# A change to a kernel

A Trainium2 kernel in raw Bass. Each change is traced through the code before it is run; then its result is given, and at the end why.

## The inputs

The reference program's inputs, by name, type and shape:

~~~text
L0_attn_X: float32 [2, 1024, 128]
L0_attn_Wq: float32 [8, 8]
L0_attn_Wk: float32 [8, 8]
L0_attn_Wv: float32 [8, 8]
L0_attn_Wo: float32 [128, 128]
L0_attn_bo: float32 [128]
L0_ffn_w_gate: float32 [128, 8]
L0_ffn_b_gate: float32 [8]
L0_ffn_W1: float32 [8, 128, 512]
L0_ffn_b1: float32 [8, 512]
L0_ffn_W2: float32 [8, 512, 128]
L0_ffn_b2: float32 [8, 128]
L1_attn_W_attn: float32 [128, 384]
L1_attn_b_attn: float32 [384]
L1_attn_W_proj: float32 [128, 128]
L1_attn_b_proj: float32 [128]
L1_attn_bias_table: float32 [32, 16]
L1_ffn_W_gate: float32 [128, 8]
L1_ffn_b_gate: float32 [8]
L1_ffn_W1: float32 [8, 128, 128]
L1_ffn_b1: float32 [8, 128]
L1_ffn_W2: float32 [8, 128, 128]
L1_ffn_b2: float32 [8, 128]
L2_attn_Wq: float32 [128, 128]
L2_attn_bq: float32 [128]
L2_attn_Wk: float32 [128, 128]
L2_attn_bk: float32 [128]
L2_attn_Wv: float32 [128, 128]
L2_attn_bv: float32 [128]
L2_attn_Wo: float32 [128, 128]
L2_attn_bo: float32 [128]
L2_ffn_w_gate: float32 [352, 128]
L2_ffn_w_up: float32 [352, 128]
L2_ffn_w_down: float32 [128, 352]
L3_attn_ln_w: float32 [128]
L3_attn_ln_b: float32 [128]
L3_attn_Wh: float32 [128, 512]
L3_attn_bh: float32 [512]
L3_attn_Wqk: float32 [128, 128]
L3_attn_bqk: float32 [128]
L3_attn_qk_w: float32 [4, 128]
L3_attn_qk_b: float32 [4, 128]
L3_attn_rel_table: float32 [32]
L3_attn_Wout: float32 [256, 128]
L3_attn_bout: float32 [128]
L3_ffn_attn_mask: bool [512, 512]
L3_ffn_Wg: float32 [128, 16]
L3_ffn_Wq: float32 [16, 128, 64]
L3_ffn_bq: float32 [16, 64]
L3_ffn_Wkv: float32 [16, 128, 128]
L3_ffn_bkv: float32 [16, 128]
L3_ffn_Wo: float32 [16, 64, 128]
L3_ffn_bo: float32 [128]
L3_ffn_ln_g: float32 [128]
L3_ffn_ln_b: float32 [128]
~~~

## The kernel

This version passes the check below. Parts that the changes do not touch are left out, as marked.

~~~python
from contextlib import ExitStack
import numpy as np
import concourse.bass as bass
from concourse import mybir
F32 = mybir.dt.float32
BF16 = mybir.dt.bfloat16
I32 = mybir.dt.int32
ALU = mybir.AluOpType
ACT = mybir.ActivationFunctionType
AX = mybir.AxisListType
P = 128
BATCH = 2
# ... lines 13 to 16 left out
HEADS = 16
# ... lines 18 to 26 left out
QUAD = 4
NQUAD = BATCH * HEADS // QUAD
# ... lines 29 to 33 left out
HALF = P // 2
REACH = 112
NEARBY = HALF + REACH
# ... lines 37 to 45 left out
EARLY = [34, 39, 44, 49, 64]
class Order:
# ... lines 48 to 52 left out
    def settle(self):
        if self.base is None:
# ... lines 55 to 69 left out
def front_phase(nc, S, name, layer, xn, loads=None):
    with nc.cleanup_on_exit(), ExitStack() as ctx:
# ... lines 72 to 75 left out
        first = loads is not None
# ... lines 77 to 104 left out
        def _(pe):
# ... lines 106 to 109 left out
            for c in range(CHUNKS + 1):
# ... lines 111 to 118 left out
                if k < 0:
                    continue
# ... lines 121 to 149 left out
        def _(act):
# ... lines 151 to 160 left out
            def middle(j):
# ... lines 162 to 166 left out
            for c in range(CHUNKS + 1):
# ... lines 168 to 171 left out
                if k < 0:
                    continue
                for side in range(2):
# ... lines 175 to 181 left out
                    if j >= 1:
                        middle(j - 1)
            middle(2 * CHUNKS - 1)
# ... lines 185 to 190 left out
        def _(dve):
            own = Order(nc, ctx, dve, f"{name}_dve")
            nc.vector.memset(eps[:], LN_EPS).then_inc(eps_set, 1)
            if first:
                for i in range(2):
                    own.done(nc.vector.memset(S.wfp[352 - 2 * P:P, (3 * i + 2) * P:(3 * i + 3) * P], 0.0))
                for q in range(6, NQUAD + 1):
# ... lines 198 to 322 left out
def router(S):
    at = 6 * P
    place = {}
    for n, cols in (("pick", NT * EXPERTS), ("rank", NT * EXPERTS), ("count", EXPERTS), ("blocks", EXPERTS), ("end", EXPERTS),
# ... lines 327 to 342 left out
def load_first_pass(eng, S, causal, q, pr, jj):
# ... lines 344 to 347 left out
    if causal:
        dmas.append(eng.dma_start(S.bias_a[64 * jj:64 * (jj + 1), buf, pr, :], S.hankel(q * QUAD + (2 * pr + jj), PARTS)))
    return dmas
def unit_columns(unit, causal):
    return (512 * unit[2], min(512 * (unit[2] + 1), (unit[1] + 1) * P)) if causal else (0, SEQ)
def first_pass_starts(uses, groups, lows, causal):
    n = len(uses)
    cost = [0.3 if type(u) is str else 0.2 + np.ptp(unit_columns(u, causal)) / 1000 for u in uses]
    total = sum(cost)
    before = np.cumsum([0] + cost * 3) / total
    width = np.array([512 - lo for lo in lows])
    begun = np.concatenate([[0], np.cumsum(width) / width.sum()])
    second = [h for h, kt in groups].index(1)
    rows = LATENCY[causal]
    ahead = max(before[uses.index("turn") + 1] + rows, before[n + uses.index("late") + 1] + rows - begun[second])
# ... lines 363 to 383 left out
def attention_phase(nc, S, name, causal, loads=(), weights=None, sort=False):
    HTILES = BT // 2
    units = [(pr, qt, k, jj) for h in range(2) for pr in range(2) for qt in range(HTILES * h, HTILES * (h + 1))
             for k in range(1 + h if causal else 1) for jj in range(2)]
    uses = units[:2] + ["late"] + units[2:18] + ["turn"] + units[18:]
    USES = len(uses)
    LATE, TURN = uses.index("late"), uses.index("turn")
    NM, WIDE = (4, 512) if causal else (2, SEQ)
    groups = [(h, kt) for h in range(2) for kt in range(4 * h + 4 if causal else BT)]
    lows = [max(kt * P - 512 * h, 0) if causal else 0 for h, kt in groups]
    starts = first_pass_starts(uses, groups, lows, causal)
    G = len(groups)
    opening = EARLY + starts[len(EARLY):] if causal else starts
# ... lines 397 to 399 left out
    layer = 1 if causal else 0
    tiles_from = NQUAD * USES + 1
    tile_every = (starts[0] - (tiles_from - NQUAD * USES)) // BT
    A_DMA, B_DMA = (96, 176) if causal else (64, 112)
    AROWS, BROWS = (ROWS + BT, SROWS + BT) if causal else (ROWS, SROWS)
    COLS = HALF if causal else P
    assert G % 2 == 0 and starts[0] < USES + LATE
    with nc.cleanup_on_exit(), ExitStack() as ctx:
# ... lines 408 to 410 left out
        if causal:
# ... lines 412 to 416 left out
        if weights is not None:
# ... lines 418 to 438 left out
        if sort:
            E = EXPERTS
            R = router(S)
# ... lines 442 to 464 left out
        def _(sp):
            def load_a(q, pr):
                for jj in range(2):
                    for dma in load_first_pass(sp, S, causal, q, pr, jj):
                        dma.then_inc(a_loaded[pr], 16)
            def load_b(q, buf):
# ... lines 471 to 478 left out
                if causal:
# ... lines 480 to 499 left out
            ahead = causal
# ... lines 501 to 508 left out
            for q in range(NQUAD):
                if q:
                    sp.wait_ge(m_empty, NM + q * USES + (LATE + 1))
# ... lines 512 to 522 left out
                sp.wait_ge(m_empty, NM + q * USES + (TURN + 1))
# ... lines 524 to 527 left out
                if q + 1 == NQUAD:
# ... lines 529 to 536 left out
            sp.wait_ge(m_empty, NM + NQUAD * USES + 1)
            load_rows(NQUAD - 1, 1)
            if sort:
# ... lines 540 to 547 left out
        def _(pool):
# ... lines 549 to 556 left out
            def add_bias():
                if sort:
# ... lines 559 to 562 left out
            def reach(q, use):
                pool.wait_ge(m_full, q * USES + use)
# ... lines 565 to 574 left out
            def slots():
                order = Order(nc, ctx, pool, f"{name}_slots")
                over_t = lambda a: a.unsqueeze(1).to_broadcast([P, NT, E])
                count, blocks, end, first, rank = (R[n] for n in ("count", "blocks", "end", "first", "rank"))
                order.step(nc.gpsimd.tensor_scalar(count, count, MAGIC, None, ALU.add))
                order.step(nc.gpsimd.tensor_scalar(blocks, count, MAGIC, None, ALU.subtract))
                order.step(nc.gpsimd.tensor_copy(end, blocks))
                for e in range(1, E):
                    order.step(nc.gpsimd.tensor_tensor(end[:, e:e + 1], end[:, e - 1:e], blocks[:, e:e + 1], ALU.add))
                nc.gpsimd.tensor_tensor(first, end, blocks, ALU.subtract).then_inc(ends_ready, 1)
# ... lines 585 to 592 left out
            def load_sorted(first, end):
                pool.dma_start(S.sorted[:, first:end, :], S.sorted_dram.rearrange("(b p) c -> p b c", p=P)[:, first:end, :]
# ... lines 595 to 614 left out
            if not sort:
                add_bias()
                for q in range(NQUAD - 1):
# ... lines 618 to 665 left out
            pool.wait_ge(sums_loaded, 16 * (NQUAD - 1))
            pool.wait_ge(rows_moved, 16 * QUAD * (NQUAD - 3))
        @block.tensor
        def _(pe):
            def transpose_maxima(n, units_done, quads_done, h):
                pe.wait_ge(m_empty, max(NM + units_done, n + 1))
                if quads_done and causal:
# ... lines 673 to 675 left out
            def a_use(q, use):
                bank = (q * USES + use) % NM
                if q == 0 and use == LATE:
                    return
                if uses[use] in ("late", "turn"):
                    late = uses[use] == "late"
                    transpose_maxima(q * USES + use, q * USES + (use - 2), q if late else 0, 1 if late else 0)
                    yield
                    return
                pr, qt, k, jj = uses[use]
                if (qt, jj) == (0, 0):
                    if q:
                        pe.wait_ge(a_loaded[pr], A_DMA * q)
                    else:
                        pe.wait_ge(S.first_loaded[pr], A_DMA)
                pe.wait_ge(m_empty, q * USES + (use + 1))
                left, right = unit_columns(uses[use], causal)
                rows, mine = slice(64 * jj, 64 * jj + AROWS), slice(64 * jj, 64 * (jj + 1))
                turn = S.anti[mine, 64 * (1 - jj):64 * (2 - jj)]
                for lo in range(left, right, 512):
                    hi = min(lo + 512, right)
                    at = [qt * P + COLS * c for c in range(P // COLS)]
                    near = [(max(n - REACH, lo), min(n + HALF, hi)) if causal else (0, 0) for n in at]
                    for c, (first, end) in enumerate(near):
                        last = nc.tensor.matmul(mbank[COLS * c:COLS * (c + 1), bank, lo - left:hi - left],
                                                S.a_still[rows, q % 2, pr, at[c]:at[c] + COLS],
                                                S.a_moving[rows, q % 2, pr, lo:hi],
                                                start=True, stop=first >= end)
                    yield
                    for c, (first, end) in enumerate(near):
                        if first < end:
                            shift = REACH - at[c]
                            last = nc.tensor.matmul(mbank[COLS * c:COLS * (c + 1), bank, first - left:end - left], turn,
                                                    bias_a[mine, q % 2, pr, first + shift:end + shift], start=False, stop=True)
                    yield
                last.then_inc(m_full, 2 if (q, use) == (0, LATE - 1) else 1)
            def scores(q, g, j, buf):
                h, kt = groups[g]
                s = g * QUAD + j
                pr, jj = j // 2, j % 2
                if kt == 0:
                    pe.wait_ge(rows_loaded[h], q * 64 + 64)
                step = q * STEPS + s
                pe.wait_ge(p_full, step + (NE if s == 0 and (STEPS - 1) % NE == 0 else 1))
                lo = lows[g]
                rows, mine = slice(64 * jj, 64 * jj + BROWS), slice(64 * jj, 64 * (jj + 1))
                turn = S.anti[mine, 64 * (1 - jj):64 * (2 - jj)]
                near = causal and kt >= 4 * h - 1
                for c in range(P // COLS):
                    at = kt * P + COLS * c
                    last = nc.tensor.matmul(ebank[COLS * c:COLS * (c + 1), s % NE, lo:512],
                                            S.b_still[rows, buf, pr, at:at + COLS], S.b_moving[rows, buf, h, pr, lo:512],
                                            start=True, stop=not near)
                yield
                for part in range(PARTS if near else 0):
                    for c in range(2):
                        at = kt * P + HALF * c - 512 * h
                        first, end = max(at, 0), min(at + NEARBY, 512)
                        if first < end:
                            last = nc.tensor.matmul(ebank[HALF * c:HALF * (c + 1), s % NE, first:end], turn,
                                                    bias_b[mine, buf, pr, part, first - at:end - at],
                                                    start=False, stop=part == PARTS - 1)
                    yield
                last.then_inc(e_full, 1)
            def values(q, g, buf):
                h, kt = groups[g]
                if kt == 0:
                    pe.wait_ge(acc_empty, q * 2 + (h + 1))
                pe.wait_ge(p_full, q * STEPS + (g * QUAD + QUAD + NE))
                lo = lows[g]
                for j in range(QUAD):
                    last = nc.tensor.matmul(acc[32 * j:32 * (j + 1), lo:512], slot_v[:, buf, j, kt, :],
                                            probs[:, g % 2, j, lo:512], start=kt == 0,
                                            stop=g + 1 == G or groups[g + 1][0] != h)
                last.then_inc(p_empty, 1)
            def issue(*steps):
                steps = list(steps)
                while steps:
                    steps = [s for s in steps if next(s, True) is None]
            def turn(q):
                buf = q % 2
                pe.wait_ge(b_loaded[buf], q // 2 * B_DMA + B_DMA)
                for g in range(G):
# ... lines 759 to 764 stand in the diff
                        issue(scores(q, g, 2, buf))
                        previous(q, g)
                        issue(scores(q, g, 3, buf))
                        issue(first_pass(middle, end))
                    else:
                        issue(scores(q, g, 0, buf))
                        issue(scores(q, g, 1, buf))
                        issue(first_pass(n, middle))
                        issue(scores(q, g, 2, buf))
                        previous(q, g)
                        issue(scores(q, g, 3, buf))
                        issue(first_pass(middle, end))
            def previous(q, g):
                if g:
# ... lines 779 to 787 stand in the diff
                    elif n >= tiles_from and (n - tiles_from) % tile_every == 0 and (n - tiles_from) // tile_every < BT:
                        projected((n - tiles_from) // tile_every)
                        yield
            def projected(t):
                n = tiles_from + t
                pe.wait_ge(m_empty, NQUAD * USES + max(t + 2, NM + 1))
                pe.wait_ge(divided, 1)
                project_tile(nc, S, layer, t, mbank[:, n % NM, 0:P]).then_inc(m_full, 1)
            def bias_rows(side):
                if side == 0:
                    pe.wait_ge(table_loaded, 32)
                    pe.wait_ge(rel_filled, 1)
                to = ebank[0:HEADS, NE - 1, 0:W] if side else acc[0:HEADS, 0:W]
                nc.tensor.matmul(to, rel, table[:, side * W:(side + 1) * W], start=True, stop=True).then_inc(rows_full, 1)
            pe.sem_inc(p_empty, 2)
            pe.wait_ge(zeroed, 1)
            if sort:
# ... lines 805 to 811 stand in the diff
        @block.scalar
        def _(act):
            nc.scalar.preload_act_table(ACT.Exp)
            for k in range(CHUNKS // BATCH):
                for side in range(2):
                    for dma in store_split(act, S, k, side, OTHERS):
                        dma.then_inc(S.stored[k], 16)
            if sort:
                act.wait_ge(rows_full, 1)
                nc.scalar.copy(brow, acc[0:HEADS, 0:W]).then_inc(acc_empty, 1)
                act.sem_inc(p_full, NE - 1)
                act.wait_ge(rows_full, 2)
                nc.scalar.copy(bparts[:, 3, :], ebank[0:HEADS, NE - 1, 0:W]).then_inc(p_full, 1)
            else:
                act.sem_inc(p_full, NE)
                act.sem_inc(acc_empty, 1)
            act.wait_ge(m_empty, NM + (TURN + 1))
            for dma in load_maxima(act, 0, 0, 1):
                dma.then_inc(rows_loaded[0], 16)
            def copy_out(n):
                q, h = divmod(n, 2)
                end = max(g for g in range(G) if groups[g][0] == h)
                act.wait_ge(p_empty, q * G + (end + 3))
                nc.scalar.copy(S.vo[:, q, 512 * h:512 * (h + 1)], acc[:]).then_inc(acc_empty, 1)
            for q in range(NQUAD):
                for g, (h, kt) in enumerate(groups):
                    act.wait_ge(p_empty, q * G + (g + 1))
                    for j in range(QUAD):
                        s = g * QUAD + j
                        act.wait_ge(e_full, q * STEPS + (s + 1))
                        if kt == 0 and j == 3 and q + h:
                            copy_out(2 * q + h - 1)
                        nc.scalar.activation(probs[:, g % 2, j, lows[g]:512], ebank[:, s % NE, lows[g]:512],
                                             ACT.Exp).then_inc(p_full, 1)
            copy_out(2 * NQUAD - 1)
        @block.vector
        def _(dve):
            dve.sem_inc(m_empty, NM)
            nc.vector.memset(negmax[:], 0.0).then_inc(zeroed, 1)
            if sort:
                nc.vector.memset(rel[BUCKETS:BUCKETS + 1, :], 1.0).then_inc(rel_filled, 1)
            dve.wait_ge(zeroed, 1)
            def split(index, number, loads, bank, h):
                dve.wait_ge(m_full, index)
                if loads is not None:
                    dve.wait_ge(rows_loaded[h], loads)
                src = mbank[0:2 * BT, bank, 0:P]
                nc.vector.tensor_copy(mparts[:, h, 0, :], src).then_inc(part_ready, 1)
                dve.wait_ge(part_ready, number)
                nc.vector.tensor_tensor(mparts[:, h, 1, :], src, mparts[:, h, 0, :],
                                        ALU.subtract).then_inc(m_empty, 1)
            def invert():
                dve.wait_ge(sums_loaded, 16 * BQ)
                nc.vector.reciprocal(inverse[:], S.sums[:]).then_inc(inverted, 1)
            def quad(q, loaded, earlier):
                for use, what in enumerate(uses):
                    if use == TURN + 3 and q == BQ + 2:
                        invert()
                    index = q * USES + (use + 1)
                    if what == "late":
                        if q:
                            split(index, q * 2, q * 64 - 64 if earlier else None, (index - 1) % NM, 1)
                    elif what == "turn":
                        split(index, q * 2 + 1, q * 64 if loaded else None, (index - 1) % NM, 0)
                    else:
                        pr, qt, k, jj = what
                        dve.wait_ge(m_full, index)
                        at = jj * BT + pr * HTILES + qt % HTILES
                        to = negmax2 if k else negmax[:, qt // HTILES, :]
                        left, right = unit_columns(what, causal)
                        nc.vector.tensor_reduce(to[:, at:at + 1], mbank[:, (index - 1) % NM, 0:right - left],
                                                AX.X, ALU.max, negate=True
                                                ).then_inc(m_empty, 2 if (q, use) == (0, LATE - 1) else 1)
                if causal:
                    dve.wait_ge(m_empty, NM + (q + 1) * USES)
                    nc.vector.tensor_tensor(negmax[:, 1, :], negmax[:, 1, :], negmax2[:], ALU.min
                                            ).then_inc(combined, 1)
            for q in range(NQUAD):
                quad(q, q >= 1, q >= 2)
            split(NQUAD * USES + 1, NQUAD * 2, NQUAD * 64 - 64, NQUAD * USES % NM, 1)
            if sort:
# ... lines 893 to 895 left out
                order.step(nc.vector.tensor_tensor(R["past"], numbers.unsqueeze(2).to_broadcast([P, NB, E]),
                                                   R["end"].unsqueeze(1).to_broadcast([P, NB, E]), ALU.is_ge))
# ... lines 898 to 921 left out
            if weights is not None:
# ... lines 923 to 938 left out
            def add_tiles(first, end):
                for t in range(first, end):
# ... lines 941 to 946 left out
            if weights is not None:
# ... lines 948 to 954 left out
            dve.wait_ge(m_empty, NM + NQUAD * USES + 1 + BT)
# ... lines 956 to 958 left out
def experts_and_projection(nc, S, name):
    BETWEEN = [9, 12, 15, 18]
    YB = 6
    with nc.cleanup_on_exit(), ExitStack() as ctx:
# ... lines 963 to 973 left out
        bank = lambda n, k: ctx.enter_context(nc.psum_tensor(f"{name}_{n}", [P, k, 512], F32))
        tp, hp, yp = bank("tp", 1), bank("hp", 2), bank("yp", 1)
        pr = bank("pr", 2)
        (turned, x_ready, h_full, h_done, y_full, raw_ready, y_ready, tokens_ready, summed, w_ready,
         sums_loaded, rows_moved, inverted, inverse_stored, inverses_loaded, divided, product, added) = (
            sem(n) for n in ("turned", "x_ready", "h_full", "h_done", "y_full", "raw_ready", "y_ready",
                             "tokens_ready", "summed", "w_ready", "sums_loaded", "rows_moved", "inverted", "inverse_stored",
                             "inverses_loaded", "divided", "product", "added"))
# ... lines 982 to 988 left out
        def _(pe):
# ... lines 990 to 1012 left out
            def project(i):
# ... lines 1014 to 1017 left out
                project_tile(nc, S, 0, BT + i, pr[:, i % 2, 0:P]).then_inc(product, 1)
# ... lines 1019 to 1047 left out
        def _(dve):
# ... lines 1049 to 1060 left out
            def project(i):
                dve.wait_ge(product, i + 1)
# ... lines 1063 to 1109 left out
        def _(sp):
            gather_sums(sp, S, NQUAD - 1).then_inc(sums_loaded, 16)
            for dma in gather_rows(sp, S, NQUAD - 1):
# ... lines 1113 to 1127 left out
def moe_phase(nc, S, name, w1, b1, w2, b2):
# ... lines 1129 to 1135 left out
    with nc.cleanup_on_exit(), ExitStack() as ctx:
# ... lines 1137 to 1149 left out
        sums_loaded, rows_moved, inverted, inverse_stored, inverses_loaded, divided, product, projected = (
            sem(n) for n in ("sums_loaded", "rows_moved", "inverted", "inverse_stored", "inverses_loaded", "divided", "product",
# ... lines 1152 to 1171 left out
        def _(pe):
# ... lines 1173 to 1196 left out
            def project(k):
# ... lines 1198 to 1203 left out
                last.then_inc(product, 1)
# ... lines 1205 to 1215 left out
        def _(act):
            for i, (c, e) in enumerate(pairs):
# ... lines 1218 to 1222 left out
                if c == 0:
                    continue
# ... lines 1225 to 1257 left out
        def _(sp):
            gather_sums(sp, S, NQUAD - 1).then_inc(sums_loaded, 16)
            for dma in gather_rows(sp, S, NQUAD - 1):
# ... lines 1261 to 1272 left out
        def _(dve):
# ... lines 1274 to 1317 left out
            for i, (c, e) in enumerate(pairs):
# ... lines 1319 to 1329 left out
                if i in PROJECT:
                    k = PROJECT.index(i)
                    part = S.x[:, BT + CT * k:BT + CT * (k + 1), :]
                    dve.wait_ge(product, k + 1)
# ... lines 1334 to 1353 left out
def fp4_steps(nc, own, src, out, blocks, tmp):
# ... lines 1355 to 1360 left out
    own.step(V.tensor_reduce(big, wide(src), AX.X, ALU.max, apply_absolute_value=True))
# ... lines 1362 to 1368 left out
    if out is None:
# ... lines 1370 to 1373 left out
def second_phase(nc, S, name):
    F = 352
    FC = [(0, P), (P, P), (2 * P, F - 2 * P)]
    G = 2
    NG = NT // G
    W = CT * P
    HALF = NT * P // 2
    with nc.cleanup_on_exit(), ExitStack() as ctx:
# ... lines 1382 to 1417 left out
        bank = lambda n, b: ctx.enter_context(nc.psum_tensor(f"{name}_{n}", [P, b, 512], F32))
# ... lines 1419 to 1421 left out
        (eps_set, ones_set, var_ready, std_ready, xn_ready, tp_full, tp_empty, q_full, q_expo, q_relu, q_ready, k_full,
         z_ready, k_expo, k_relu, k_ready, v_full, v_ready, kv_full, kv_taken, state_ready, biased, xu_ready, xq_ready,
         o_full, den_ready, r_ready, y_ready, y_turned, y_copied, product, moved, lifted, x_left,
         gu, siluted, h_ready, rounded, hq_ready, h_turned, h_copied, down, added) = (
            sem(n) for n in (
# ... lines 1427 to 1429 left out
                "r_ready", "y_ready", "y_turned", "y_copied", "product", "moved", "lifted", "x_left", "gate_up", "silu", "h_ready",
# ... lines 1431 to 1438 left out
        def _(pe):
# ... lines 1440 to 1513 left out
            def project_y(g):
# ... lines 1515 to 1520 left out
                last.then_inc(product, 1)
# ... lines 1522 to 1585 left out
        def _(act):
# ... lines 1587 to 1614 left out
            def take_y(g):
                act.wait_ge(y_turned, g + 1)
                if g >= 2:
                    act.wait_ge(product, g - 1)
# ... lines 1619 to 1685 left out
        def _(dve):
# ... lines 1687 to 1759 left out
            def move(g):
                dve.wait_ge(product, g + 1)
# ... lines 1762 to 1815 left out
            def measure(first, end):
                dve.wait_ge(added, end)
                for t in range(first, end):
                    own.done(V.bn_stats(stats[:, t, :], S.x[:, t, :]))
                own.settle()
                for t in range(first, end):
# ... lines 1822 to 1862 left out
        bank = lambda n, k: ctx.enter_context(nc.psum_tensor(f"{name}_{n}", [P, k, 512], F32))
# ... lines 1864 to 2152 left out
def tile_masks():
    i = np.arange(SEQ)
    mine = i[None, :] // P == np.arange(BT)[:, None]
    second = i[None, :] % P >= HALF
    return np.stack([(mine & second).astype(np.float32), np.where(mine & ~second, NEG, 0.0).astype(np.float32)], axis=1)
# ... lines 2158 to 2170 left out
    earlier = i[:, None] // GROUP < i[None, :] // GROUP
# ... lines 2172 to 2242 left out
    S.first_stored = nc.alloc_semaphore(f"first_stored_{layer}")
    S.stored = [nc.alloc_semaphore(f"stored{k}_{layer}") for k in range(CHUNKS)]
    S.first_loaded = [nc.alloc_semaphore(f"first_loaded{pr}_{layer}") for pr in range(2)]
def network(nc, I, out, layers=(0, 1, 2, 3)):
    with ExitStack() as ctx:
        sb = lambda n, s, d=F32: ctx.enter_context(nc.sbuf_tensor(n, s, d))
        S = Store()
        S.x = sb("x", [P, NT, P])
        S.xn = sb("xn", [P, NT, P])
        S.xnT = sb("xnT", [P, TOK])
        S.ident = sb("ident", [P, P])
        S.anti32 = sb("anti32", [P, P])
        S.anti = sb("anti", [P, P], BF16)
        S.b_row = sb("b_row", [P, 6, P])
        S.b2col = sb("b2col", [P, 1])
        S.same_head = sb("same_head", [P, P])
        S.head_of = sb("head_of", [P, HEADS])
        S.wfp = sb("wfp", [P, 6 * P + 352])
        S.bqk_raw = sb("bqk_raw", [P, 2])
        S.bqk = sb("bqk", [P, 2])
        S.wt0 = sb("wt0", [P, 3, P])
        S.wot = sb("wot", [P, 4, P])
        S.gate_w = sb("gate_w", [P, 2, EXPERTS])
        S.gate_b = sb("gate_b", [P, 2, EXPERTS])
        S.falling = sb("falling", [P, EXPERTS])
        S.b1 = sb("b1", [P, EXPERTS])
        S.ranks = sb("ranks", [P, 3 * P + 2 * EXPERTS + NT + NB])
        S.slot = sb("slot", [P, NT], I32)
        S.expert_at = sb("expert_at", [P, NB], I32)
        S.b2_1 = sb("b2_1", [EXPERTS, P])
        S.w_dram = nc.dram_tensor("w_rows", (EXPERTS, TOK), F32).ap()
        S.quad_mask = sb("quad_mask", [P, 2, P])
        S.lin_mask = sb("lin_mask", [P, P])
        S.table3 = sb("table3", [BUCKETS, 2 * P])
        S.rel3 = sb("rel3", [BUCKETS, 1])
        S.wh3 = sb("wh3", [P, 4 * P])
        S.wqk3 = sb("wqk3", [P, P])
        S.wo3 = sb("wo3", [P, 2, P])
        S.bh3 = sb("bh3", [P, HIDDEN])
        S.col3 = sb("col3", [P, 3])
        S.ln3 = sb("ln3", [P, 2])
        S.row3 = sb("row3", [P, 3, P])
        S.aff3_raw = sb("aff3_raw", [P, 8])
        S.aff3 = sb("aff3", [P, 8])
        S.row3_dram = nc.dram_tensor("row3_dram", (1, 2 * P), F32).ap()
        S.bv = S.b_row[:, 2, :]
        stack = nc.dram_tensor("stack", (BATCH, P, NP_, 2, SEQ), BF16)
        S.trow = nc.dram_tensor("trow", (BATCH * HEADS, PARTS + 1, P + NEAR), BF16)
        S.stack = stack.ap()
        S.stack_heads = S.stack.rearrange("b (h d) n s t -> (b h) (d n) (s t)", h=HEADS)
        def hankel(n, part):
            at = S.trow.ap()[bass.ds(n, 1)].offset
            W = P + NEAR
            if part is None:
                return bass.AP(S.trow, at + P - HALF, [[1, HALF], [W, PARTS], [1, NEARBY]])
            return bass.AP(S.trow, at + part * W + NEAR - NEARBY, [[1, HALF], [1, NEARBY]])
        S.hankel = hankel
        first_half = ctx.enter_context(ExitStack())
        early = lambda n, s, d=F32: first_half.enter_context(nc.sbuf_tensor(n, s, d))
        S.vo = early("vo", [P, NQUAD + 1, SEQ])
        S.a_still = early("a_still", [P, 2, 2, SEQ], BF16)
        S.a_moving = early("a_moving", [P, 2, 2, SEQ], BF16)
        S.b_still = early("b_still", [P, 2, 2, SEQ], BF16)
        S.b_moving = early("b_moving", [P, 2, 2, 2, 512], BF16)
        S.wa1 = early("wa1", [P, 3 * P])
        S.inverse_dram = nc.dram_tensor("inverses", (HEADS * SEQ,), F32).ap()
        S.sums = early("sums", [P, P])
        S.heads_out = early("heads_out", [P, 2, P])
        S.sorted_dram = nc.dram_tensor("sorted_rows", (NB * P, ROW), F32).ap()
        S.spread_dram = nc.dram_tensor("spread_rows", (TOK + NB * P, P), F32).ap()
        S.expert_rows = I["expert_rows"]
        S.empty_rows = I["empty_rows"][:, 0:ROW]
        layer0 = ctx.enter_context(ExitStack())
        mine = lambda n, s, d=F32: layer0.enter_context(nc.sbuf_tensor(n, s, d))
        S.xr = mine("xr", [P, NT, ROW])
        S.expert = mine("expert", [P, EXPERTS, ERW])
        S.sorted = mine("sorted", [P, NB, ROW])
        S.wqk = [[S.wt0[:, 0, :], S.wt0[:, 1, :]], [S.wa1[:, 0:P], S.wa1[:, P:2 * P]]]
        S.wv = [S.wt0[:, 2, :], S.wa1[:, 2 * P:3 * P]]
        S.buckets, S.bias_table, S.tile_masks = I["buckets"], I["L1_attn_bias_table"], I["tile_masks"]
        if 0 in layers:
            with nc.cleanup_on_exit(), ExitStack() as both:
# ... lines 2325 to 2329 left out
                attention_phase(nc, S, "a0", False, late_loads(S, I), sort=True)
            experts_and_projection(nc, S, "m0")
        layer0.close()
        S.w1_1 = early("w1_1", [P, EXPERTS, P])
        S.w2_1 = early("w2_1", [P, EXPERTS, 1, P])
        S.logit = early("logit", [P, NT, EXPERTS])
        S.w = early("w", [P, NT, EXPERTS])
# ... lines 2337 to 2347 left out
        S.mv3 = sb("mv3", [P, NT, 2])
        S.std3 = sb("std3", [P, 2, NT])
        S.eps3 = sb("eps3", [P, 2])
# ... lines 2351 to 2395 left out
~~~

## The check

Each version is built for the chip and then run in the instruction-level simulator with its race detector on. The run must end, and the outputs must be finite and agree with the reference within bounds. A version can fail by a data race, a semaphore race, a deadlock, NaN or inf, wrong values, a read of memory that it has not written, or a refusal by the build. The simulator fills memory that was never written with NaN and refuses most reads of bytes that still belong to an earlier tile.

## Change 1, to the kernel above

~~~diff
--- before.py
+++ after.py
@@ -759,6 +759,7 @@
                     at = starts if q else opening
                     n, end = q * USES + at[g], q * USES + at[g + 1]
                     middle = (n + end) // 2
+                    n, middle, end = whole(n), whole(middle), whole(end)
                     if causal:
                         issue(scores(q, g, 0, buf), scores(q, g, 1, buf))
                         issue(first_pass(n, middle))
@@ -779,9 +780,22 @@
                     values(q, g - 1, q % 2)
                 elif q:
                     values(q - 1, G - 1, (q - 1) % 2)
+            def paired(n):
+                return n < NQUAD * USES and type(uses[n % USES]) is tuple and uses[n % USES][3] == 0
+            def whole(n):
+                return n + 1 if causal and n and paired(n - 1) else n
             def first_pass(n, end):
+                second = None
                 for n in range(n, end):
-                    if n < NQUAD * USES:
+                    if n == second:
+                        continue
+                    if causal and n + 1 < end and paired(n):
+                        second = n + 1
+                        pair = [a_use(n // USES, n % USES), a_use(second // USES, second % USES)]
+                        while pair:
+                            pair = [unit for unit in pair if next(unit, True) is None]
+                            yield
+                    elif n < NQUAD * USES:
                         yield from a_use(n // USES, n % USES)
                     elif n == NQUAD * USES:
                         transpose_maxima(n, n, NQUAD, 1)
@@ -805,7 +819,7 @@
                 for side in range(2):
                     issue(first_pass(10 * side, 10 * side + 10))
                     bias_rows(side)
-            issue(first_pass(20 if sort else 0, opening[0]))
+            issue(first_pass(20 if sort else 0, whole(opening[0])))
             for q in range(NQUAD):
                 turn(q)
             values(NQUAD - 1, G - 1, (NQUAD - 1) % 2)
~~~

### Trace

1. The hunks, in order:
 - `turn`: `n, middle, end` each pass through `whole`. This moves the cut points of the first pass between score groups.
 - New `paired(n)` and `whole(n)`, indices only.
 - `first_pass`: in the causal phase two `a_use` generators (n and n+1) are stepped alternately. This touches `mbank` banks n%4 and (n+1)%4, the waits on `m_empty`, `a_loaded` and `first_loaded`, and the increments of `m_full`.
 - The opening call now ends at `whole(opening[0])`.

2. The use table. The causal groups have kt up to 8, and `512 * h` gives two halves, so SEQ is 1024, BT 8 and HTILES 4. Units: h=0 gives 2·4·1·2 = 16, h=1 gives 2·4·2·2 = 32, total 48. USES = 50, LATE = 2, TURN = 19. Uses 0,1 are units 0,1; uses 3..18 are units 2..17; uses 20..49 are units 18..47. Even units have jj=0, so pairs are (0,1), (3,4) ... (17,18), (20,21) ... (48,49). Can a pair straddle "late", "turn" or a quad? No: each stretch has an even number of units and starts at jj=0.

3. Coverage of the cuts. `whole` returns n+1 exactly when n-1 is a jj=0 use. EARLY gives 34 → 34 (use 33 is unit 31, jj=1), 39 → 40 (use 38 is unit 36, jj=0), 44 → 44, 49 → 50, 64 → 65 (63 is use 13, unit 12). Equal inputs give equal outputs and the map never decreases, so neighbouring ranges still meet without gap or repeat wherever they met before. Within a range, `second` skips the partner. The opening range 0..34 starts with pair (0,1). The construction of `starts` beyond its head is not printed, but the old ranges already needed adjacent ends, and `whole` preserves that.

4. End of the phase. 400 = 8·50: `whole(400)` tests `paired(399)`, use 49, jj=1, false. For 401 and above `n < NQUAD * USES` is false. Pair (398,399) therefore precedes `n == NQUAD * USES`, and the projection tiles keep their indices.

5. Generator mechanics. `next(unit, True)` is None at a bare yield and True at the end, so finished units leave the list. A unit yields twice per `lo`. A causal unit has at most 512 columns, so it has one `lo`. Issue order is: waits and base matmuls of n; waits and base matmuls of n+1; near-diagonal matmuls of n; those of n+1; then the two `then_inc` calls. Does n's late `then_inc` land on the wrong instruction? `last` is local to each generator, so it stays on n's own last matmul. `scores(q, g, 0, buf), scores(q, g, 1, buf)` already attach `e_full` in this delayed manner.

6. Order of the `m_full` increments. Both members share pr, qt and k, so their `near` lists are alike. With near parts, n's last comes before n+1's last. Without them (qt=5, k=0: 640-112 = 528 against 512, empty) `last` is the base matmul, again n first. The Trainium skill's TensorE page says matmuls start and complete in program order, across row groups too. So `m_full >= n+1` means n is complete. Pair (0,1) of quad 0 adds 1 and then 2, reaching 3, and the skipped late use is accounted for as before.

7. Banks. Use n waits `m_empty >= n+1` with 4 credits given by `dve.sem_inc(m_empty, NM)`, so reduction n-4 is done. Its partner waits n+2, so n-3 is done.
 - Pair (3,4): waits 4 and 5. Value 5 needs reduction 0, the last user of bank 0.
 - Pair (5,6): 6 waits for 7 = 4+1+2, supplied by uses 0 and 1. Bank 2 was not used by the skipped late.
 - Pair (20,21): 21 waits for 22, supplied through use 17, bank 1.
 
 Four banks hold two open uses with no reliance on the pair itself. With NM = 2 in the non-causal phase pairing is disabled by `causal and`.

8. Accumulation bits. Does `start=True` of n+1 clear n's bits before n's `start=False` matmul? The PSUM page confines a clear to the output's own 2 KiB bank and written quadrants. n%4 and (n+1)%4 differ, so n's bits survive. Inside a use, c=0 and c=1 write partitions 0..63 and 64..127, separate quadrants. The row tiles at 0 and 64 write different banks, so the warning about two row tiles in one bank does not apply.

9. Operands of the pair. Buffer q%2 and pair pr are common to both. The load wait sits in the jj=0 member, which is issued first, and `A_DMA` covers both jj. `turn` reads `S.anti` at `mine` as before. Reloading follows `m_empty` counts, thus completed reductions, which follow each unit's last matmul. Interleaving does not let a reload run ahead of a read.

10. Deadlock from the earlier issue. Only a jj=1 member is pulled across a cut, and its own wait needs reduction n-4. Which of those can hold the vector engine? n=6 needs the late split (use 2), n=23 needs the turn split (use 19).
 - The late split of q waits `rows_loaded[1] >= q * 64 - 64`, rows of quad q-2, which scores of quad q-2 already waited for.
 - The turn split of q waits `rows_loaded[0] >= q * 64`, rows of quad q-1. Use 23 of q is issued within turn(q-1) or later, as `starts[0]` is not small (the opening reaches 34), and after scores(q-1, 0) waited for that same value.
 - `invert` in quad 6 precedes use 22. n=26 is a jj=0 use, so no moved member is first to meet it.
 
 The pulled member therefore adds no dependence on later PE work.

11. Transposes. `transpose_maxima` for late waits `NM + units_done` with uses 0 and 1 excluded; for turn, 17 counts uses 0..16, all of h=0. Its issue place relative to the uses is unchanged: pair (17,18) still lies before 19. The vector engine runs its uses in the same order, so `negmax` writes keep their order against the transposes. Lines 673 to 675 are not printed; the order they act on is unaltered.

12. Build points. `paired` and `whole` are defined before the first call of `turn(q)`. No memory or semaphore is added, and matmul shapes are unchanged.

13. Weighing. No fault was found. The riskiest access is the base matmul of n+1 while n's bank still awaits its near-diagonal matmul. It is closed by `bank = (q * USES + use) % NM` with NM = 4, and by `pe.wait_ge(m_empty, q * USES + (use + 1))`. The residual risk lies in the unprinted `starts` and loads. The forecast is a pass.

Verdict before the run: it passes the check (chance of passing: 90 in 100).

### Result

The version passed the check. It also gave the right result on a Trainium2 chip.

## Why change 1 passed

A near version failed with a data race:

~~~text
PsumBankConflict: PSUM bank conflict (core 0): DVE READ(a1_mbank) and the earlier PE WRITE(a1_mbank) both use PSUM bank 1, partitions 0-31, and nothing orders them: the earlier instruction is PE instruction #2107 and engine DVE is only synchronized with PE instructions through #2106.
Prior Instruction I-8249 :  PE Matmult out=[dt.float32@a1_mbank_set+528:[[2048, 64], [1, 176]]] in=[dt.bfloat16@bias_a_set+45232:[[704, 64], [1, 176]], dt.bfloat16@anti_set+8192:[[128, 64], [1, 64]]] start_tensor_calc=False stop_tensor_calc=True tile_size=(64, 64) tile_position=(64, 0) 
[cut]
~~~

From that version to this one:

~~~diff
--- before.py
+++ after.py
@@ -760,4 +760,5 @@
                     n, end = q * USES + at[g], q * USES + at[g + 1]
                     middle = (n + end) // 2
+                    n, middle, end = whole(n), whole(middle), whole(end)
                     if causal:
                         issue(scores(q, g, 0, buf), scores(q, g, 1, buf))
@@ -780,6 +781,8 @@
                 elif q:
                     values(q - 1, G - 1, (q - 1) % 2)
-            def product(n):
-                return n < NQUAD * USES and type(uses[n % USES]) is tuple
+            def paired(n):
+                return n < NQUAD * USES and type(uses[n % USES]) is tuple and uses[n % USES][3] == 0
+            def whole(n):
+                return n + 1 if causal and n and paired(n - 1) else n
             def first_pass(n, end):
                 second = None
@@ -787,5 +790,5 @@
                     if n == second:
                         continue
-                    if causal and n + 1 < end and product(n) and product(n + 1):
+                    if causal and n + 1 < end and paired(n):
                         second = n + 1
                         pair = [a_use(n // USES, n % USES), a_use(second // USES, second % USES)]
@@ -817,5 +820,5 @@
                     issue(first_pass(10 * side, 10 * side + 10))
                     bias_rows(side)
-            issue(first_pass(20 if sort else 0, opening[0]))
+            issue(first_pass(20 if sort else 0, whole(opening[0])))
             for q in range(NQUAD):
                 turn(q)
~~~

Pairing is most fragile where `last.then_inc(m_full, ...)` sits on a unit's own last matmul. A unit with no near part has its increment on its base matmul, issued before its partner's near matmuls. `m_full` only counts, so that increment can stand in for the partner's. Here `paired(n)` requires `uses[n % USES][3] == 0`, and `whole` keeps the jj=1 partner in the range. Both members then share pr, qt and k, hence equal `near` lists, and their increments fire in unit order (the TensorE page: matmuls complete in program order).

The near version paired any two adjacent units. Its cuts for quad 0 include 39, 44 and the middle 41, so it paired uses 41 and 42: (pr 1, qt 5, k 1, jj 1) with (1, 6, 0, 0). Use 42 has no near part, so its increment precedes use 41's near matmuls, and the reduction waiting for `m_full` 42 starts early. The message fits: bank 1 = 41 % 4, offset 528 = 512 + 16, width 176, `tile_position=(64, 0)` meaning jj=1, and PE #2107 just past #2106. The quad is not named, so use 41 of quad 0 is likely. The counting rule comes from the code; the conflict comes from the message.

The trace in hindsight. The forecast was right. Step 6 decided it: equal `near` lists keep the `m_full` increments in order; steps 2 and 3 supply the alignment it needs. Step 13 calls bank separation the riskiest point, while the near version, with the same four banks, broke on the increment order. One reason in step 10 is false: use 23 of q falls within turn(q-1) or later because `starts[0]` is not too large (`assert G % 2 == 0 and starts[0] < USES + LATE` keeps it below 52), not because it "is not small". A large `starts[0]` would issue that use sooner, so the conclusion stands on the assert. Step 2 is also loose: `range(4 * h + 4 ...)` takes kt only to 7. The 8 for BT and the 1024 for SEQ in step 2 are inferred from printed slices and fit the message's 528 and 176. "quad 6" in step 10 depends on BQ, which is not printed, and step 3 takes the rest of `starts` on trust. The pass settles these doubts for the simulator; the separate chip run gave the right result.

To carry over. When matmul groups that signal one counting semaphore are interleaved, check for every pair that can form, cut points included, that each group's signalling instruction is issued after all matmuls of the groups counted before it.
